# Start of the cross-attention key phase: sharing the Wk low-part split between engines, and interleaving the first layernorm's statistics with the key sums

A Trainium2 kernel in raw Bass, reviewed for correctness before it was run.

## The reference

~~~python
import numpy as np
import jax
import jax.numpy as jnp
def _softmax(x, axis=-1):
    return jax.nn.softmax(x, axis=axis)
def _gelu(x):
    return jax.nn.gelu(x, approximate=True)
def _silu(x):
    return jax.nn.silu(x)
def _sigmoid(x):
    return jax.nn.sigmoid(x)
def _layernorm(x, axis=-1, eps=1e-05):
    m = jnp.mean(x, axis=axis, keepdims=True)
    v = jnp.var(x, axis=axis, keepdims=True)
    return (x - m) / jnp.sqrt(v + eps)
def _scatter_add(tgt, idx, src, axis=0):
    return tgt.at[idx].add(src)
def _segment_sum(src, seg, n):
    return jax.ops.segment_sum(src, seg, n)
kernel_name = 'mk_perceiver_d1_seqx_r4_ddf743'
def setup_inputs(seed: int=0):
    np.random.seed(seed)
    _w = jnp.asarray
    def _rec_inputs():
        import jax
        import jax.numpy as jnp
        _rk = jax.random.key(seed)
        x = -0.0003929 + 0.9999 * jax.random.normal(jax.random.fold_in(_rk, 1), (8, 64, 512), jnp.float32)
        _lenS = 64 - jax.random.randint(jax.random.fold_in(_rk, 7), (8,), 0, max(1, 64 // 4) + 1, jnp.int32)
        _lenS2 = 256 - jax.random.randint(jax.random.fold_in(_rk, 8), (8,), 0, max(1, 256 // 4) + 1, jnp.int32)
        _ctx_1024P = jax.random.normal(jax.random.fold_in(_rk, 11), (8, 16, 256), jnp.float32)
        _ctx_1024c = jax.random.dirichlet(jax.random.fold_in(_rk, 511), 0.3 * jnp.ones((16,), jnp.float32), (8, 256))
        _ctx_1024t = jnp.einsum('bsk,bkd->bsd', _ctx_1024c, _ctx_1024P)
        _ctx_1024t = _ctx_1024t * jax.lax.rsqrt(jnp.mean(jnp.square(_ctx_1024t)) + 1e-12) * 0.953939
        ctx_1024 = 0.000227908 + 0.99994 * (_ctx_1024t + 0.3 * jax.random.normal(jax.random.fold_in(_rk, 611), (8, 256, 256), jnp.float32))
        return (x, ctx_1024)
    x, ctx_1024 = _rec_inputs()
    def _L0_xattn_setup():
        import jax, jax.numpy as jnp
        import numpy as np
        EPS = 1e-05
        def rmsnorm(x, g, eps=EPS):
            var = jnp.mean(jnp.square(x), axis=-1, keepdims=True)
            return x * jax.lax.rsqrt(var + eps) * g
        key = jax.random.key(seed)
        ks = jax.random.split(key, 8)
        B, Sq, Skv = (2, 1024, 128)
        dim, cdim, H, D = (512, 256, 16, 128)
        inner = H * D
        s = lambda f: 1.0 / np.sqrt(f)
        return {'hidden_states': jax.random.normal(ks[0], (B, Sq, dim), jnp.float32), 'encoder_hidden_states': jax.random.normal(ks[1], (B, Skv, cdim), jnp.float32), 'Wq': jax.random.normal(ks[2], (dim, inner), jnp.float32) * s(dim), 'Wk': jax.random.normal(ks[3], (cdim, inner), jnp.float32) * s(cdim), 'Wv': jax.random.normal(ks[4], (cdim, inner), jnp.float32) * s(cdim), 'Wo': jax.random.normal(ks[5], (inner, dim), jnp.float32) * s(inner), 'gq': jnp.ones((D,), jnp.float32), 'gk': jnp.ones((D,), jnp.float32)}
    _L0_xattn_all = _L0_xattn_setup()
    _L0_xattn_in = {k: v for k, v in _L0_xattn_all.items() if k in ('Wq', 'Wk', 'Wv', 'Wo', 'gq', 'gk')}
    del _L0_xattn_all
    def _L0_attn_setup():
        import jax, jax.numpy as jnp
        import numpy as np
        NH = 16
        D = 128
        C = 64
        EPS = 1e-12
        def _l2norm(x):
            n = jnp.linalg.norm(x, axis=-1, keepdims=True)
            return x / jnp.maximum(n, EPS)
        key = jax.random.key(seed)
        ks = jax.random.split(key, 12)
        B, L, H = (4, 1024, 512)
        std = 0.02
        f32 = jnp.float32
        inp = {'hidden_states': jax.random.normal(ks[0], (B, L, H), f32), 'q_w': jax.random.normal(ks[1], (NH * D, H), f32) * std, 'q_b': jnp.zeros((NH * D,), f32), 'k_w': jax.random.normal(ks[2], (NH * D, H), f32) * std, 'k_b': jnp.zeros((NH * D,), f32), 'v_w': jax.random.normal(ks[3], (NH * D, H), f32) * std, 'v_b': jnp.zeros((NH * D,), f32), 'a_w': jax.random.normal(ks[4], (NH, H), f32) * std, 'a_b': jnp.zeros((NH,), f32), 'b_w': jax.random.normal(ks[5], (NH, H), f32) * std, 'b_b': jnp.zeros((NH,), f32), 'og_w': jax.random.normal(ks[6], (NH * D, H), f32) * std, 'o_w': jax.random.normal(ks[7], (H, NH * D), f32) * std, 'o_b': jnp.zeros((H,), f32)}
        return inp
    _L0_attn_all = _L0_attn_setup()
    _L0_attn_in = {k: v for k, v in _L0_attn_all.items() if k in ('q_w', 'q_b', 'k_w', 'k_b', 'v_w', 'v_b', 'a_w', 'a_b', 'b_w', 'b_b', 'og_w', 'o_w', 'o_b')}
    del _L0_attn_all
    def _L0_ffn_setup():
        import jax, jax.numpy as jnp
        import numpy as np
        from jax import lax
        DIM = 512
        INTER = 352
        N_EXPERTS = 32
        TOP_K = 6
        N_SHARED = 2
        CAPACITY = 512
        ROUTE_SCALE = 1.0
        def _gate(xf, gate_w):
            logits = xf @ gate_w.T
            scores = jax.nn.softmax(logits.astype(jnp.float32), axis=-1)
            top_w, top_i = lax.top_k(scores, TOP_K)
            return ((top_w * ROUTE_SCALE).astype(xf.dtype), top_i)
        def _moe(xf, gate_w, w1, w2, w3):
            T, D = xf.shape
            E, CAP = (N_EXPERTS, CAPACITY)
            top_w, top_i = _gate(xf, gate_w)
            e_flat = top_i.reshape(-1)
            t_flat = jnp.repeat(jnp.arange(T), TOP_K)
            w_flat = top_w.reshape(-1)
            order = jnp.argsort(e_flat)
            e_s, t_s, w_s = (e_flat[order], t_flat[order], w_flat[order])
            counts = jnp.zeros((E,), jnp.int32).at[e_s].add(1)
            starts = jnp.concatenate([jnp.zeros((1,), jnp.int32), jnp.cumsum(counts)[:-1]])
            pos = jnp.arange(T * TOP_K, dtype=jnp.int32) - starts[e_s]
            valid = pos < CAP
            buf_idx = jnp.where(valid, e_s * CAP + pos, E * CAP)
            xbuf = jnp.zeros((E * CAP + 1, D), xf.dtype).at[buf_idx].set(xf[t_s])
            xb = xbuf[:E * CAP].reshape(E, CAP, D)
            h = jax.nn.silu(jnp.einsum('ecd,edi->eci', xb, w1)) * jnp.einsum('ecd,edi->eci', xb, w3)
            ob = jnp.einsum('eci,eid->ecd', h, w2).reshape(E * CAP, D)
            ob = jnp.concatenate([ob, jnp.zeros((1, D), ob.dtype)], axis=0)
            y_pairs = ob[buf_idx] * w_s[:, None]
            y = jnp.zeros((T, D), xf.dtype).at[t_s].add(y_pairs)
            return y
        key = jax.random.key(seed)
        ks = jax.random.split(key, 9)
        B, S = (4, 512)
        si = INTER * N_SHARED
        inputs = {'x': jax.random.normal(ks[0], (B, S, DIM), jnp.float32), 'gate_w': jax.random.normal(ks[1], (N_EXPERTS, DIM), jnp.float32), 'w1': jax.random.normal(ks[2], (N_EXPERTS, DIM, INTER), jnp.float32) * DIM ** (-0.5), 'w2': jax.random.normal(ks[3], (N_EXPERTS, INTER, DIM), jnp.float32) * INTER ** (-0.5), 'w3': jax.random.normal(ks[4], (N_EXPERTS, DIM, INTER), jnp.float32) * DIM ** (-0.5), 'sw1': jax.random.normal(ks[5], (DIM, si), jnp.float32) * DIM ** (-0.5), 'sw2': jax.random.normal(ks[6], (si, DIM), jnp.float32) * si ** (-0.5), 'sw3': jax.random.normal(ks[7], (DIM, si), jnp.float32) * DIM ** (-0.5)}
        return inputs
    _L0_ffn_all = _L0_ffn_setup()
    _L0_ffn_in = {k: v for k, v in _L0_ffn_all.items() if k in ('gate_w', 'w1', 'w2', 'w3', 'sw1', 'sw2', 'sw3')}
    del _L0_ffn_all
    return {'x': x, 'ctx_1024': ctx_1024, 'L0_xattn_Wq': _L0_xattn_in['Wq'], 'L0_xattn_Wk': _L0_xattn_in['Wk'], 'L0_xattn_Wv': _L0_xattn_in['Wv'], 'L0_xattn_Wo': _L0_xattn_in['Wo'], 'L0_xattn_gq': _L0_xattn_in['gq'], 'L0_xattn_gk': _L0_xattn_in['gk'], 'L0_attn_q_w': _L0_attn_in['q_w'], 'L0_attn_q_b': _L0_attn_in['q_b'], 'L0_attn_k_w': _L0_attn_in['k_w'], 'L0_attn_k_b': _L0_attn_in['k_b'], 'L0_attn_v_w': _L0_attn_in['v_w'], 'L0_attn_v_b': _L0_attn_in['v_b'], 'L0_attn_a_w': _L0_attn_in['a_w'], 'L0_attn_a_b': _L0_attn_in['a_b'], 'L0_attn_b_w': _L0_attn_in['b_w'], 'L0_attn_b_b': _L0_attn_in['b_b'], 'L0_attn_og_w': _L0_attn_in['og_w'], 'L0_attn_o_w': _L0_attn_in['o_w'], 'L0_attn_o_b': _L0_attn_in['o_b'], 'L0_ffn_gate_w': _L0_ffn_in['gate_w'], 'L0_ffn_w1': _L0_ffn_in['w1'], 'L0_ffn_w2': _L0_ffn_in['w2'], 'L0_ffn_w3': _L0_ffn_in['w3'], 'L0_ffn_sw1': _L0_ffn_in['sw1'], 'L0_ffn_sw2': _L0_ffn_in['sw2'], 'L0_ffn_sw3': _L0_ffn_in['sw3']}
def reference(x, ctx_1024, L0_xattn_Wq, L0_xattn_Wk, L0_xattn_Wv, L0_xattn_Wo, L0_xattn_gq, L0_xattn_gk, L0_attn_q_w, L0_attn_q_b, L0_attn_k_w, L0_attn_k_b, L0_attn_v_w, L0_attn_v_b, L0_attn_a_w, L0_attn_a_b, L0_attn_b_w, L0_attn_b_b, L0_attn_og_w, L0_attn_o_w, L0_attn_o_b, L0_ffn_gate_w, L0_ffn_w1, L0_ffn_w2, L0_ffn_w3, L0_ffn_sw1, L0_ffn_sw2, L0_ffn_sw3):
    import jax
    import jax.numpy as jnp
    def _L0_xattn_ref(hidden_states, encoder_hidden_states, Wq, Wk, Wv, Wo, gq, gk):
        import jax, jax.numpy as jnp
        import numpy as np
        EPS = 1e-05
        def rmsnorm(x, g, eps=EPS):
            var = jnp.mean(jnp.square(x), axis=-1, keepdims=True)
            return x * jax.lax.rsqrt(var + eps) * g
        B, Sq, _ = hidden_states.shape
        Skv = encoder_hidden_states.shape[1]
        D = gq.shape[0]
        H = Wq.shape[1] // D
        scale = 1.0 / np.sqrt(D)
        q = (hidden_states @ Wq).reshape(B, Sq, H, D)
        k = (encoder_hidden_states @ Wk).reshape(B, Skv, H, D)
        v = (encoder_hidden_states @ Wv).reshape(B, Skv, H, D)
        q = rmsnorm(q, gq)
        k = rmsnorm(k, gk)
        scores = jnp.einsum('bqhd,bkhd->bhqk', q, k) * scale
        attn = jax.nn.softmax(scores, axis=-1)
        out = jnp.einsum('bhqk,bkhd->bqhd', attn, v)
        out = out.reshape(B, Sq, H * D)
        return out @ Wo
    def _L0_attn_ref(hidden_states, q_w, q_b, k_w, k_b, v_w, v_b, a_w, a_b, b_w, b_b, og_w, o_w, o_b):
        import jax, jax.numpy as jnp
        import numpy as np
        NH = 16
        D = 128
        C = 64
        EPS = 1e-12
        def _l2norm(x):
            n = jnp.linalg.norm(x, axis=-1, keepdims=True)
            return x / jnp.maximum(n, EPS)
        B, L, H = hidden_states.shape
        nh, d, c = (NH, D, C)
        hs = hidden_states
        q = (hs @ q_w.T + q_b).reshape(B, L, nh, d)
        k = (hs @ k_w.T + k_b).reshape(B, L, nh, d)
        v = (hs @ v_w.T + v_b).reshape(B, L, nh, d)
        beta = jax.nn.softplus(hs @ b_w.T + b_b)
        scale = float(d) ** 0.5
        qn = _l2norm(q / scale)
        kn = _l2norm(k / scale)
        gv = beta[..., None] * v
        nchunks = L // c
        def to_chunks(x):
            return x.reshape(B, nchunks, c, nh, d).transpose(0, 1, 3, 2, 4)
        qc, kc, gvc = (to_chunks(qn), to_chunks(kn), to_chunks(gv))
        attn = jnp.einsum('bnhid,bnhjd->bnhij', qc, kc)
        pos = jnp.arange(c, dtype=jnp.float32)
        dist = jnp.clip(pos[None, :] - pos[:, None], 0.0, None)
        decay = jnp.exp(-0.1 * dist)
        causal = pos[None, :] <= pos[:, None]
        mask = jnp.where(causal, decay, 0.0)
        out = jnp.einsum('bnhij,bnhjd->bnhid', attn * mask, gvc)
        out = out.transpose(0, 1, 3, 2, 4).reshape(B, L, nh * d)
        gate = jax.nn.silu(hs @ og_w.T)
        out = out * gate
        return out @ o_w.T + o_b
    def _L0_ffn_ref(x, gate_w, w1, w2, w3, sw1, sw2, sw3):
        import jax, jax.numpy as jnp
        import numpy as np
        from jax import lax
        DIM = 512
        INTER = 352
        N_EXPERTS = 32
        TOP_K = 6
        N_SHARED = 2
        CAPACITY = 512
        ROUTE_SCALE = 1.0
        def _gate(xf, gate_w):
            logits = xf @ gate_w.T
            scores = jax.nn.softmax(logits.astype(jnp.float32), axis=-1)
            top_w, top_i = lax.top_k(scores, TOP_K)
            return ((top_w * ROUTE_SCALE).astype(xf.dtype), top_i)
        def _moe(xf, gate_w, w1, w2, w3):
            T, D = xf.shape
            E, CAP = (N_EXPERTS, CAPACITY)
            top_w, top_i = _gate(xf, gate_w)
            e_flat = top_i.reshape(-1)
            t_flat = jnp.repeat(jnp.arange(T), TOP_K)
            w_flat = top_w.reshape(-1)
            order = jnp.argsort(e_flat)
            e_s, t_s, w_s = (e_flat[order], t_flat[order], w_flat[order])
            counts = jnp.zeros((E,), jnp.int32).at[e_s].add(1)
            starts = jnp.concatenate([jnp.zeros((1,), jnp.int32), jnp.cumsum(counts)[:-1]])
            pos = jnp.arange(T * TOP_K, dtype=jnp.int32) - starts[e_s]
            valid = pos < CAP
            buf_idx = jnp.where(valid, e_s * CAP + pos, E * CAP)
            xbuf = jnp.zeros((E * CAP + 1, D), xf.dtype).at[buf_idx].set(xf[t_s])
            xb = xbuf[:E * CAP].reshape(E, CAP, D)
            h = jax.nn.silu(jnp.einsum('ecd,edi->eci', xb, w1)) * jnp.einsum('ecd,edi->eci', xb, w3)
            ob = jnp.einsum('eci,eid->ecd', h, w2).reshape(E * CAP, D)
            ob = jnp.concatenate([ob, jnp.zeros((1, D), ob.dtype)], axis=0)
            y_pairs = ob[buf_idx] * w_s[:, None]
            y = jnp.zeros((T, D), xf.dtype).at[t_s].add(y_pairs)
            return y
        shape = x.shape
        xf = x.reshape(-1, DIM)
        y = _moe(xf, gate_w, w1, w2, w3)
        shared = jax.nn.silu(xf @ sw1) * (xf @ sw3) @ sw2
        return (y + shared).reshape(shape)
    x = x + _L0_xattn_ref(_layernorm(x, axis=-1), ctx_1024, L0_xattn_Wq, L0_xattn_Wk, L0_xattn_Wv, L0_xattn_Wo, L0_xattn_gq, L0_xattn_gk)
    x = x + _L0_attn_ref(_layernorm(x, axis=-1), L0_attn_q_w, L0_attn_q_b, L0_attn_k_w, L0_attn_k_b, L0_attn_v_w, L0_attn_v_b, L0_attn_a_w, L0_attn_a_b, L0_attn_b_w, L0_attn_b_b, L0_attn_og_w, L0_attn_o_w, L0_attn_o_b)
    x = x + _L0_ffn_ref(_layernorm(x, axis=-1), L0_ffn_gate_w, L0_ffn_w1, L0_ffn_w2, L0_ffn_w3, L0_ffn_sw1, L0_ffn_sw2, L0_ffn_sw3)
    return x
_drawn_inputs = setup_inputs
def setup_inputs(seed=0):
    import zlib
    import numpy as np
    out = dict(_drawn_inputs(seed))
    spreads = {'L0_xattn_gq': (1.0, 0.2),
     'L0_xattn_gk': (1.0, 0.2),
     'L0_attn_q_b': (0.0, 0.356),
     'L0_attn_k_b': (0.0, 0.1),
     'L0_attn_v_b': (0.0, 0.1),
     'L0_attn_a_b': (0.0, 0.1),
     'L0_attn_b_b': (0.0, 0.8),
     'L0_attn_o_b': (0.0, 0.1)}
    factors = {}
    for name, (base, spread) in spreads.items():
        noise = np.random.default_rng([zlib.crc32(name.encode()), seed]).standard_normal(out[name].shape)
        drawn = base * np.exp(spread * noise) if base else spread * noise
        out[name] = jnp.asarray(drawn.astype(out[name].dtype))
    for name, factor in factors.items():
        out[name] = (out[name] * factor).astype(out[name].dtype)
    return out
~~~

## The kernel before

This version passed the check below.

Parts that the change does not touch are left out, as marked.

~~~python
from contextlib import ExitStack
import concourse.bass as bass
from concourse import mybir
ALU = mybir.AluOpType
ACT = mybir.ActivationFunctionType
AX = mybir.AxisListType
F32 = mybir.dt.float32
F32R = mybir.dt.float32r
I32 = mybir.dt.int32
P = 128
LN_EPS = 1e-5
RMS_EPS = 1e-5
L2_EPS = 1e-12
TOP_K = 6
def perceiver_block(nc, x_in, ctx_in, ctxT_in, Wq, Wk, WkT, Wv, Wo, gq, gk,
                    qwT, q_b, kwT, k_b, vwT, v_b, bwT, b_b, ogwT, owT, o_b,
                    gwT, w1, w2, w3, out):
    T, D = x_in.shape
    NKV, C = ctx_in.shape
    INNER = Wq.shape[1]
    H = INNER // P
    B = 8
    SQ = T // B
    SKV = NKV // B
    TT, DC, CC, KT = T // P, D // P, C // P, NKV // P
    KPB = SKV // P
    HP = H // 2
    JB = 4
    G4 = 512
    RSD = float(P) ** -0.5
    stack = ExitStack()
    with stack:
        def sem(name):
            return stack.enter_context(nc.semaphore(name))
        def sbuf(where, name, shape, dt=F32):
            return where.enter_context(nc.sbuf_tensor(name, shape, dt))
        ps = stack.enter_context(nc.psum_tensor("ps", [P, 8, 512], F32))
# ... lines 38 to 73 left out
        ctxT = sbuf(xat, "ctxT", [P, CC, NKV])
        ctx = sbuf(xat, "ctx", [P, KT, C])
        gqk = sbuf(xat, "gqk", [P, 3])
        wq_raw = sbuf(xat, "wq_raw", [P, DC, 2 * P])
# ... lines 78 to 88 left out
        qpT = sbuf(xat, "qpT", [P, CC, B, 2, SQ])
        xn_a = qpT[:, :, :, :, :].rearrange("p c b k q -> p (c b k q)").rearrange("p (t d) -> p t d", t=TT)
        rms = sbuf(xat, "rms", [P, B])
        rq = sbuf(xat, "rq", [P, B])
# ... lines 93 to 126 left out
        E = gwT.shape[1]
        FF = w1.shape[2]
        FC = -(-FF // P)
        FW = [min(P, FF - c * P) for c in range(FC)]
        CAP = T
        CT = CAP // P
        MI = E + T * TOP_K // P
        ML = MI + 3
# ... lines 135 to 179 left out
        EXPERT, LOADED, SLOT, ODD = range(4)
# ... lines 181 to 190 left out
        xn_dram = nc.dram_tensor("xn_scratch", [T + P, D], F32)
        y_dram = nc.dram_tensor("y_scratch", [T + P, D], F32)
        rk_dram = nc.dram_tensor("rk_scratch", [H, NKV], F32)
        consts = sem("consts")
        x_in_s, ctx_in_s, g_in_s = sem("x_in"), sem("ctx_in_s"), sem("g_in")
        ctxT_arrived = [sem(f"ctxT_arrived{g}") for g in range(4)]
        wk_arrived = [sem(f"wk_arrived{g}") for g in range(4)]
        dve_step = sem("dve_step")
        xn_ready, xT_ps, xT_hi_s, xT_ready = sem("xn_ready"), sem("xT_ps"), sem("xT_hi_s"), sem("xT_ready")
        cT_hi_s, cT_ready, wk_hi_s, wk_ready = sem("cT_hi_s"), sem("cT_ready"), sem("wk_hi_s"), sem("wk_ready")
        k_ps, sqk_ready, sqk_free = sem("k_ps"), sem("sqk_ready"), sem("sqk_free")
        rkT_ready, scratch_io = sem("rkT_ready"), sem("scratch_io")
        small_ps, small_dve, small_hi, small_lo, small_act = (
            sem("small_ps"), sem("small_dve"), sem("small_hi"), sem("small_lo"), sem("small_act"))
        PS_RKT, PS_BETAT, PS_BETA, PS_LOGITST, PS_LOGITS, PS_POS, PS_PREFIX, PS_LIST, PS_TOKENS = 2, 3, 4, 5, 6, 7, 8, 9, 10
        AC_BETA, AC_LOGITS = 1, 2
        DV_SSK, DV_RK, DV_KQB, DV_VALID, DV_ORDER, DV_LISTS, DV_SEATS, DV_TOKENS = 2, 3, 4, 5, 6, 7, 8, 9
        SP_BETA, SP_ROUTER = 1, 2
        IO_RK, IO_SPARE, IO_TOKENS = 32, 64, 80
        wq_in, wq_hi_s, wq_ready = sem("wq_in"), sem("wq_hi_s"), sem("wq_ready")
        wkT_in, wkT_hi_s, wkT_ready = sem("wkT_in"), sem("wkT_hi_s"), sem("wkT_ready")
        wv_in, wv_hi_s, wv_ready = sem("wv_in"), sem("wv_hi_s"), sem("wv_ready")
        rkB_in = [sem(f"rkB_in{j}") for j in range(JB)]
        q_ps, sq_ready, ss_ps, qn_hi_s, qn_split = sem("q_ps"), sem("sq_ready"), sem("ss_ps"), sem("qn_hi_s"), sem("qn_split")
        qp_ps, qp_ready = sem("qp_ps"), sem("qp_ready")
        s_ps, s_ready, nmx_ready, p_ready, pn_ready = sem("s_ps"), sem("s_ready"), sem("nmx_ready"), sem("p_ready"), sem("pn_ready")
        pT_ps, pT_ready, u_ps, u_hi_s, u_ready = sem("pT_ps"), sem("pT_ready"), sem("u_ps"), sem("u_hi_s"), sem("u_ready")
        ao_ps, ao_ready = sem("ao_ps"), sem("ao_ready")
        wo_in = [sem("wo_in0"), sem("wo_in1")]
        wo_hi_s, wo_ready, ao_split, wo_mm, y_ps = sem("wo_hi_s"), sem("wo_ready"), sem("ao_split"), sem("wo_mm"), sem("y_ps")
        x_ready = sem("x_ready")
        out_done = sem("out_done")
        lw_in = [sem(f"lw_in{n}") for n in range(4)]
        lw_hi_s = [sem(f"lw_hi_s{n}") for n in range(4)]
        lw_ready = [sem(f"lw_ready{n}") for n in range(4)]
        lin_in = sem("lin_in")
        mask_ready = sem("mask_ready")
        sp_dve, sp_act = sem("sp_dve"), sem("sp_act")
        kq_ps, kq_sq_ready, k_ss_ps, k_norm, k_guard, k_recip = (
            sem("kq_ps"), sem("kq_sq_ready"), sem("k_ss_ps"), sem("k_norm"), sem("k_guard"), sem("k_recip"))
        q_sqh_ready, q_sq_split, q_ss_ps, q_norm, q_recip, q_n = (
            sem("q_sqh_ready"), sem("q_sq_split"), sem("q_ss_ps"), sem("q_norm"), sem("q_recip"), sem("q_n"))
        v_scale_ready = sem("v_scale_ready")
        v_ps, v_biased, v_ready = sem("v_ps"), sem("v_biased"), sem("v_ready")
        og_ps, sg_ready, at_ps, at_ready, o_ps = sem("og_ps"), sem("sg_ready"), sem("at_ps"), sem("at_ready"), sem("o_ps")
        moe_in, pool_consts, rt_dve, rt_act = sem("moe_in"), sem("pool_consts"), sem("rt_dve"), sem("rt_act")
        sh_x, y_in, acc_done, acc_turn, past_loads = (
            sem("sh_x"), sem("y_in"), sem("acc_done"), sem("acc_turn"), sem("past_loads"))
        w13_in = [[sem(f"w{1 + 2 * n}_in{k}") for n in range(2)] for k in range(2)]
        w2_in = [sem("w2_in0"), sem("w2_in1")]
        w13_hi_s, w13_ready, w2_hi_s, w2_ready = sem("w13_hi_s"), sem("w13_ready"), sem("w2_hi_s"), sem("w2_ready")
        idx_ready, xe_in = sem("idx_ready"), [sem("xe_in0"), sem("xe_in1")]
        xeT_ps, xeT_hi_s, xeT_ready, h1_ps, h3_ps, h1_ready, h_ready = (
            sem("xeT_ps"), sem("xeT_hi_s"), sem("xeT_ready"), sem("h1_ps"), sem("h3_ps"), sem("h1_ready"), sem("h_ready"))
        hT_ps, hT_hi_s, hT_ready, d_ps, ob_ready = sem("hT_ps"), sem("hT_hi_s"), sem("hT_ready"), sem("d_ps"), sem("ob_ready")
        steps = [0]
        def mm3(out_ap, lh, ll, rh, rl, first=True, last=True):
            nc.tensor.matmul(out_ap, lh, rh, start=first, stop=False)
            nc.tensor.matmul(out_ap, lh, rl, start=False, stop=False)
            return nc.tensor.matmul(out_ap, ll, rh, start=False, stop=last)
        def layernorm_dve(e, n, xn):
            def step():
                e.wait_ge(dve_step, steps[0])
            for t in range(TT):
                e.bn_stats(ln_stat[:, t, :], x[:, t, :]).then_inc(dve_step, 1)
            steps[0] += TT
            step()
            for t in range(TT):
                e.bn_aggr(ln_mv[:, t, :], ln_stat[:, t, :]).then_inc(ln_var_ready, 1)
            e.wait_ge(ln_std_ready, n + 1)
            e.reciprocal(ln_rstd[:, :], ln_std[:, :]).then_inc(dve_step, 1)
            steps[0] += 1
            step()
            for t in range(TT):
                e.tensor_scalar(xn[:, t, :], x[:, t, :], ln_mv[:, t, 0:1], ln_rstd[:, t:t + 1],
                                ALU.subtract, ALU.mult).then_inc(xn_ready, 1)
        def layernorm_pe(e, n, xn):
            for t in range(TT):
                e.wait_ge(xn_ready, TT * n + t + 1)
                for c in range(DC):
                    last = e.transpose(ps[:, t, c * P:(c + 1) * P], xn[:, t, c * P:(c + 1) * P], ident[:, :])
                last.then_inc(xT_ps, 1)
        def layernorm_act_std(e, n):
            e.wait_ge(ln_var_ready, TT * (n + 1))
            e.activation(ln_std[:, :], ln_mv[:, :, 1], ACT.Sqrt, bias=eps[:, 0:1]).then_inc(ln_std_ready, 1)
        def layernorm_act_hi(e, n):
            for t in range(TT):
                e.wait_ge(xT_ps, TT * n + t + 1)
                e.activation(xT_hi[:, :, t * P:(t + 1) * P], ps[:, t, :].rearrange("p (c n) -> p c n", c=DC),
                             ACT.Copy).then_inc(xT_hi_s, 1)
        def layernorm_split_dve(e, n):
            for t in range(TT):
                e.wait_ge(xT_hi_s, TT * n + t + 1)
                tk = slice(t * P, (t + 1) * P)
                e.tensor_tensor(xT_lo[:, :, tk], ps[:, t, :].rearrange("p (c n) -> p c n", c=DC),
                                xT_hi[:, :, tk], ALU.subtract).then_inc(xT_ready, 1)
        def spans(n):
            return ((1, HP, None),) if n == 0 else ((1, 4, 0), (4, 5, 1), (5, 6, 2), (6, 7, 3), (7, HP, None))
        def wo_load(e, n, W, loads):
            Wr = W.rearrange("(h p) n -> h p n", p=P)
            for k in range(2):
                if n:
                    e.wait_ge(wo_ready, H * n + k - 1)
                e.dma_start(wo_raw[:, k, :], Wr[k]).then_inc(wo_in[k], 16)
            for i in range(1, len(loads) + 1):
                for k in range(2):
                    e.wait_ge(wo_ready, i * 2 + (H * n + k - 1))
                    e.dma_start(wo_raw[:, k, :], Wr[i * 2 + k]).then_inc(wo_in[k], 16)
                e.wait_ge(ao_ready, H * (n + 1))
                loads[i - 1]()
            with e.Fori(len(loads) + 1, HP) as i:
                for k in range(2):
                    e.wait_ge(wo_ready, i * 2 + (H * n + k - 1))
                    e.dma_start(wo_raw[:, k:k + 1, :], Wr[bass.ds(i * 2 + k, 1)].rearrange("h p n -> p h n"))\
                        .then_inc(wo_in[k], 16)
        def wo_act_head(e, n, i, k):
            e.wait_ge(wo_in[k], i * 16 + (HP * n + 1) * 16)
            e.wait_ge(ao_ready, i * 2 + (H * n + k + 1))
            if n or not isinstance(i, int):
                e.wait_ge(wo_mm, i * 2 + (H * n + k - 1))
            e.activation(wo_h[:, k, :], wo_raw[:, k, :], ACT.Copy)
            e.activation(ao_h[:, k:k + 1, :], aoT[:, bass.ds(i * 2 + k, 1), :], ACT.Copy).then_inc(wo_hi_s, 1)
        def wo_dve_head(e, n, i, k):
            e.wait_ge(wo_hi_s, i * 2 + (H * n + k + 1))
            e.tensor_tensor(ao_l[:, k:k + 1, :], aoT[:, bass.ds(i * 2 + k, 1), :], ao_h[:, k:k + 1, :],
                            ALU.subtract).then_inc(ao_split, 1)
        def wo_pool_head(e, n, i, k):
            e.wait_ge(wo_hi_s, i * 2 + (H * n + k + 1))
            e.tensor_tensor(wo_l[:, k, :], wo_raw[:, k, :], wo_h[:, k, :], ALU.subtract).then_inc(wo_ready, 1)
        def wo_first(e, n, head):
            for k in range(2):
# ... lines 322 to 340 left out
        def wo_pe_tile(k, t, first=False, last=False):
            tk = slice(t * P, (t + 1) * P)
            return mm3(ps[:, t, :], ao_h[:, k, tk], ao_l[:, k, tk], wo_h[:, k, :], wo_l[:, k, :], first, last)
        def wo_pe_wait(e, n, i, k):
# ... lines 345 to 354 left out
        def wo_pe(e, n):
# ... lines 356 to 363 left out
            e.sem_inc(wo_mm, 1)
        kvb = lambda b: slice(b * SKV, (b + 1) * SKV)
        hcol = lambda k: slice(k * P, (k + 1) * P)
        def xa_act_weights(e, p):
            e.wait_ge(wq_in, p * 16 + 16)
# ... lines 369 to 399 left out
        def xa_pool_weights(e, p):
            e.wait_ge(wq_hi_s, p + 1)
            e.tensor_tensor(wq_l[:, :, :], wq_raw[:, :, :], wq_h[:, :, :], ALU.subtract).then_inc(wq_ready, 1)
            e.wait_ge(wkT_hi_s, p + 1)
            e.tensor_tensor(wkT_l[:, :, :], wkT_raw[:, :, :], wkT_h[:, :, :], ALU.subtract).then_inc(wkT_ready, 1)
        def xa_pool_wv(e, i):
            e.wait_ge(wv_hi_s, i + 1)
            e.tensor_tensor(wv_l[:, :, :], wv_raw[:, :, :], wv_h[:, :, :], ALU.subtract).then_inc(wv_ready, 1)
        def xa_dve_scores(e, i, j):
            bb = slice(2 * j, 2 * j + 2)
            e.wait_ge(s_ps, i * 4 + (j + 1))
            e.wait_ge(rkB_in[j], i * 32 + 32)
# ... lines 412 to 417 left out
        def xa_dve_norm(e, i, j):
            bb = slice(2 * j, 2 * j + 2)
            e.wait_ge(p_ready, i * 4 + (j + 1))
            e.reciprocal(rsm[:, bb], sm[:, bb]).then_inc(rsm_ready, 1)
# ... lines 422 to 431 left out
        def xa_dve_qsplit(e, p, k):
            e.wait_ge(qn_hi_s, p * 2 + (k + 1))
            e.scalar_tensor_tensor(qn_l[:, k, :], ps[:, k, :], gqk[:, 2:3], qn_h[:, k, :], ALU.mult, ALU.subtract)\
                .then_inc(qn_split, 1)
        def xa_dve_u(e, i, j):
            e.wait_ge(u_hi_s, i * 4 + (j + 1))
            r = lambda a: a[:, :, 2 * j:2 * j + 2, :, :].rearrange("p c b k q -> p c (b k q)")
            e.tensor_tensor(r(u_l), ps[:, 4 + j % 2, :].rearrange("p (c n) -> p c n", c=CC), r(u_h),
                            ALU.subtract).then_inc(u_ready, 1)
        def xa_dve_ao(e, i):
            for k in range(2):
# ... lines 443 to 506 left out
        K_, Q_, V_, G_ = range(4)
# ... lines 508 to 510 left out
        def la_pool_split(e, n, p):
            e.wait_ge(lw_hi_s[n], p + 1)
            e.tensor_tensor(lw_l[n][:, :, :], lw_raw[n][:, :, :], lw_h[n][:, :, :], ALU.subtract).then_inc(lw_ready[n], 1)
        def la_proj(e, n, k, bank):
            for c in range(DC):
# ... lines 516 to 585 left out
        def la_dve(e, i):
            def q_split(k):
                e.wait_ge(kq_sq_ready, i * 4 + (k + 3))
                e.tensor_copy(q_sqh[:, k, :], kq_sq[:, 2 + k, :]).then_inc(q_sqh_ready, 1)
                e.wait_ge(q_sqh_ready, i * 2 + (k + 1))
                e.tensor_tensor(q_sql[:, k, :], kq_sq[:, 2 + k, :], q_sqh[:, k, :], ALU.subtract).then_inc(q_sq_split, 1)
            def q_scale(k):
                e.wait_ge(q_norm, i * 2 + (k + 1))
# ... lines 594 to 631 left out
        NSH = 2 * TT
        every = slice(None)
        LC = 3 * P
# ... lines 635 to 668 left out
        def ex_dve_w13(e, k, n, count):
            e.wait_ge(w13_hi_s, count)
            f = slice(n * FF, (n + 1) * FF)
            e.tensor_tensor(w13_l[:, k, :, f], w13_raw[:, k, :, f], w13_h[:, k, :, f], ALU.subtract).then_inc(w13_ready, 1)
        def ex_act_w2(e, k, n):
            e.wait_ge(w2_in[k], n * 32)
            e.activation(w2_h[:, k, :, :], w2_raw[:, k, :, :], ACT.Copy).then_inc(w2_hi_s, 1)
        def ex_pool_w2(e, k, n):
            e.wait_ge(w2_hi_s, n)
            e.tensor_tensor(w2_l[:, k, :, :], w2_raw[:, k, :, :], w2_h[:, k, :, :], ALU.subtract).then_inc(w2_ready, 1)
        def ex_act_silu(e, k, u):
            e.wait_ge(h1_ps, u + 1)
# ... lines 681 to 700 left out
        def ex_dve_xT(e, m, k):
            e.wait_ge(xeT_hi_s, m + 1)
            e.tensor_tensor(xeT_l[:, k, :, :].rearrange("p c n -> p (c n)"), ps[:, 4, :],
                            xeT_h[:, k, :, :].rearrange("p c n -> p (c n)"), ALU.subtract).then_inc(xeT_ready, 1)
        def ex_pe_xT(e, k, n):
            e.wait_ge(xe_in[k], n * 16)
# ... lines 707 to 804 left out
        def _(e):
            def load_ctxT(g):
                kv = slice(g * G4, (g + 1) * G4)
                e.dma_start(ctxT[:, :, kv], ctxT_in.rearrange("(c p) n -> p c n", p=P)[:, :, kv]).then_inc(ctxT_arrived[g], 16)
            def load_wk(g):
                kv = slice(g * G4, (g + 1) * G4)
                e.dma_start(wk_raw[:, :, kv], Wk.rearrange("(c p) n -> p c n", p=P)[:, :, kv]).then_inc(wk_arrived[g], 16)
            load_wk(0)
            load_ctxT(0)
            load_ctxT(1)
            e.dma_start(x[:, :, :], x_in.rearrange("(t p) d -> p t d", p=P)).then_inc(x_in_s, 16)
            load_ctxT(2)
            load_ctxT(3)
# ... lines 818 to 873 left out
                    load_w2(e, k, w2_r[E + k], w2_t[E + k])
                e.dma_start(gw_raw[:, :, :], gwT.rearrange("(c p) e -> p c e", p=P)).then_inc(moe_in, 16)
            wo_load(e, 1, owT, [lambda: shared_load(0), lambda: shared_load(1), shared_rest])
            e.wait_ge(xn_ready, 3 * TT)
            e.wait_ge(scratch_io, IO_SPARE)
            e.dma_start(xn_dram.ap()[0:T, :].rearrange("(t p) d -> p t d", p=P), xn_c[:, :, :]).then_inc(scratch_io, 16)
            last_i = last_turn(e)
            ex_load_w13(e, 0, 0)
            ex_load_w2(e, 0, 0)
            ex_load_w13(e, 1, 1)
            ex_load_w2(e, 1, 1)
            ex_load_w13(e, 2, 0)
            for m in range(2):
                ex_load_w13(e, m + 3, 1 - m)
                ex_load_w2(e, m + 2, m)
            for t in range(TT):
                e.wait_ge(sh_x, TT + t + 1)
                e.dma_start(y_dram.ap()[t * P:(t + 1) * P, :], x[:, t, :]).then_inc(y_in, 16)
            with e.Fori(1, last_i + 1) as i:
                for k in range(2):
                    ex_load_w13(e, i * 2 + (k + 3), 1 - k)
                    ex_load_w2(e, i * 2 + (k + 2), k)
            e.wait_ge(acc_done, last_i * 32 + 32)
            e.dma_start(out, y_dram.ap()[0:T, :]).then_inc(out_done, 16)
            for k in range(2):
                for s, n, uses in ((w13_in[k][0], 16, 4 - k), (w13_in[k][1], 16, 4 - k), (w2_in[k], 32, 3)):
                    e.wait_ge(s, last_i * n + uses * n)
                    e.sem_inc(past_loads, 1)
            e.wait_ge(past_loads, 6)
            e.wait_ge(out_done, 16)
        @block.gpsimd
        def _(e):
            e.memset(ident[:, :], 0.0).then_inc(consts, 1)
            e.memset(ones[:, :], 1.0).then_inc(consts, 1)
            e.memset(zeros[:, :], 0.0).then_inc(consts, 1)
            e.memset(eps[:, :], LN_EPS).then_inc(consts, 1)
            e.wait_ge(consts, 4)
            e.affine_select(out=ident[:, :], in_=ident[:, :], compare_op=ALU.not_equal, fill=1.0, base=0,
                            pattern=[[-1, P]], channel_multiplier=1).then_inc(consts, 1)
            for g in range(4):
                kv = slice(g * G4, (g + 1) * G4)
                e.wait_ge(wk_hi_s, g + 1)
                e.tensor_tensor(wk_l[:, :, kv], wk_raw[:, :, kv], wk_h[:, :, kv], ALU.subtract).then_inc(wk_ready, 1)
            xa_pool_weights(e, 0)
            with e.Fori(0, HP - 1) as i:
                xa_pool_weights(e, i + 1)
                xa_pool_wv(e, i)
            wo_first(e, 0, wo_pool_head)
            xa_pool_wv(e, HP - 1)
            wo_pool(e, 0)
            e.wait_ge(ao_ready, H)
            e.memset(mask[:, :], 1.0).then_inc(consts, 1)
            e.wait_ge(consts, 6)
            e.affine_select(out=mask[:, :], in_=mask[:, :], compare_op=ALU.is_ge, fill=0.0, base=0,
                            pattern=[[1, P]], channel_multiplier=-1).then_inc(consts, 1)
            e.wait_ge(consts, 7)
            e.affine_select(out=mask[:, SQ:P], in_=mask[:, SQ:P], compare_op=ALU.is_ge, fill=0.0, base=-SQ,
                            pattern=[[0, P - SQ]], channel_multiplier=1).then_inc(mask_ready, 1)
            e.wait_ge(small_hi, SP_BETA)
            e.tensor_tensor(bw_l[:, :, :], bw_raw[:, :, :], bw_h[:, :, :], ALU.subtract).then_inc(small_lo, 1)
            for n in range(4):
                la_pool_split(e, n, 0)
            with e.Fori(0, HP - 1) as i:
                for n in range(4):
                    la_pool_split(e, n, i + 1)
            wo_first(e, 1, wo_pool_head)
            e.wait_ge(ao_ready, 2 * H)
            e.wait_ge(wo_ready, H + 2)
            e.memset(w2_raw[FW[-1]:P, :, FC - 1, :], 0.0).then_inc(consts, 1)
            e.wait_ge(consts, 8)
            wo_pool(e, 1)
            e.wait_ge(x_ready, 2 * TT)
            e.memset(below[:, :], 1.0).then_inc(pool_consts, 1)
            e.iota(iota_e[:, :], [[1, P]], base=0, channel_multiplier=0, allow_small_or_imprecise_dtypes=True).then_inc(pool_consts, 1)
            e.iota(part_i[:, 0:1], [[0, 1]], base=0, channel_multiplier=1).then_inc(pool_consts, 1)
            e.iota(spare[:, :], [[0, 1]], base=T + 1, channel_multiplier=1, allow_small_or_imprecise_dtypes=True).then_inc(pool_consts, 1)
            e.iota(tok_1[:, :], [[P, TT]], base=1, channel_multiplier=1, allow_small_or_imprecise_dtypes=True).then_inc(pool_consts, 1)
            e.memset(strict[:, :], 1.0).then_inc(pool_consts, 1)
            e.wait_ge(pool_consts, 6)
            e.affine_select(out=below[:, :], in_=below[:, :], compare_op=ALU.is_gt, fill=0.0, base=0,
                            pattern=[[CT, E]], channel_multiplier=-1).then_inc(pool_consts, 1)
            e.affine_select(out=strict[:, :], in_=strict[:, :], compare_op=ALU.is_gt, fill=0.0, base=0,
                            pattern=[[1, P]], channel_multiplier=-1).then_inc(pool_consts, 1)
            e.wait_ge(small_hi, SP_ROUTER)
            e.tensor_tensor(gw_l[:, :, :], gw_raw[:, :, :], gw_h[:, :, :], ALU.subtract).then_inc(small_lo, 1)
            ex_pool_w2(e, 0, 1)
            ex_pool_w2(e, 1, 2)
# ... lines 961 to 986 left out
        def _(e):
            e.wait_ge(consts, 5)
            def ctxT_hi(g):
                kv = slice(g * G4, (g + 1) * G4)
                e.wait_ge(ctxT_arrived[g], 16)
                e.activation(cT_h[:, :, kv], ctxT[:, :, kv], ACT.Copy).then_inc(cT_hi_s, 1)
            def wk_hi(g):
                kv = slice(g * G4, (g + 1) * G4)
                e.wait_ge(wk_arrived[g], 16)
                e.activation(wk_h[:, :, kv], wk_raw[:, :, kv], ACT.Copy).then_inc(wk_hi_s, 1)
            def squares(g, t):
                e.wait_ge(k_ps, g * KT + (t + 1))
                e.wait_ge(sqk_free, g * KT + (t + 3))
                e.activation(sqk[:, t % 2, :], ps[:, 4 + t % 4, :], ACT.Square, scale=RSD).then_inc(sqk_ready, 1)
            e.activation(rms[:, 0:1], eps[:, :], ACT.Copy)
            wk_hi(0)
            ctxT_hi(0)
            ctxT_hi(1)
            for t in range(KT):
                squares(0, t)
                if t in (1, 4):
# ... lines 1008 to 1012 left out
            with e.Fori(1, 3) as g:
                for t in range(KT):
                    squares(g, t)
            layernorm_act_hi(e, 0)
            for t in range(KT):
                squares(3, t)
            e.wait_ge(small_dve, DV_SSK)
# ... lines 1020 to 1075 left out
            layernorm_act_std(e, 2)
            layernorm_act_hi(e, 2)
            e.wait_ge(consts, 8)
            ex_act_w2(e, 0, 1)
            e.wait_ge(small_ps, PS_LOGITST)
            e.activation(gateT[:, :], ps[0:E, 4, :], ACT.Copy).then_inc(small_act, 1)
            ex_act_w2(e, 1, 1)
            for u in range(NSH):
                if u >= 1:
                    ex_act_hT(e, (u - 1) % 2, u - 1)
                ex_act_silu(e, u % 2, u)
                if u == 0:
                    e.wait_ge(rt_dve, 1)
                    for t in range(TT):
                        last = e.activation(gate[:, t, :], ps[:, 4, t * E:(t + 1) * E], ACT.Exp, bias=r_small[:, 0, t:t + 1],
                                            accum_out=r_small[:, 1, t:t + 1])
                    last.then_inc(rt_act, 1)
                if u == NSH - 2:
                    last_act = last_turn(e)
                    ex_act_w13(e, 0, 0, 2)
                    ex_act_w13(e, 0, 1, 2)
            ex_act_xT(e, 0, 0)
            ex_act(e, 0, 0)
            ex_act(e, 0, 1)
            with e.Fori(1, last_act + 1) as i:
                ex_act(e, i, 0)
                ex_act(e, i, 1)
            ex_act_hT(e, 1, last_act * 2 + (NSH + 1))
        @block.vector
        def _(e):
            def ctxT_lo(g):
                kv = slice(g * G4, (g + 1) * G4)
                e.wait_ge(cT_hi_s, g + 1)
                e.tensor_tensor(cT_l[:, :, kv], ctxT[:, :, kv], cT_h[:, :, kv], ALU.subtract).then_inc(cT_ready, 1)
            def sums(g, t):
                e.wait_ge(sqk_ready, g * KT + (t + 1))
                e.tensor_reduce(ssk[:, t, bass.ds(g * 4, 4)], sqk[:, t % 2, :].rearrange("p (h n) -> p h n", n=P),
                                AX.X, ALU.add).then_inc(sqk_free, 1)
            e.sem_inc(sqk_free, 4)
            ctxT_lo(0)
            ctxT_lo(1)
            for t in range(KT):
                sums(0, t)
                if t in (1, 4):
                    ctxT_lo(2 + t // 4)
            e.wait_ge(g_in_s, 32)
            e.tensor_tensor(gqk[:, 2:3], gqk[:, 0:1], gqk[:, 1:2], ALU.mult).then_inc(small_dve, 1)
            e.wait_ge(x_in_s, 16)
            layernorm_dve(e, 0, xn_a)
            with e.Fori(1, 3) as g:
                for t in range(KT):
                    sums(g, t)
            layernorm_split_dve(e, 0)
            for t in range(KT):
                sums(3, t)
            e.wait_ge(sqk_free, 4 * KT + 4)
            e.sem_inc(small_dve, 1)
            e.wait_ge(rk_sqrt, 1)
            e.reciprocal(ssk[:, :, :], rk_rms[:, :, :]).then_inc(dve_step, 1)
            steps[0] += 1
            e.wait_ge(dve_step, steps[0])
            e.tensor_scalar(ssk[:, :, :], ssk[:, :, :], RSD, None, ALU.mult).then_inc(small_dve, 1)
            for k in range(2):
                xa_dve_qsplit(e, 0, k)
            xa_dve_rq(e, 0)
            def pair(i, more):
                e.wait_ge(rq_ready, i + 1)
                xa_dve_scores(e, i, 0)
                xa_dve_scores(e, i, 1)
                xa_dve_norm(e, i, 0)
                xa_dve_scores(e, i, 2)
                xa_dve_norm(e, i, 1)
                xa_dve_scores(e, i, 3)
                xa_dve_norm(e, i, 2)
                xa_dve_norm(e, i, 3)
                if more:
                    xa_dve_qsplit(e, i + 1, 0)
                    xa_dve_qsplit(e, i + 1, 1)
                    xa_dve_rq(e, i + 1)
                xa_dve_u(e, i, 0)
                for j in range(1, JB):
                    xa_dve_u(e, i, j)
                xa_dve_ao(e, i)
            with e.Fori(0, HP - 1) as i:
                pair(i, True)
            wo_first(e, 0, wo_dve_head)
            pair(HP - 1, False)
            wo_dve(e, 0)
# ... lines 1164 to 1168 left out
            def step(ins):
                steps[0] += 1
                ins.then_inc(dve_step, 1)
                e.wait_ge(dve_step, steps[0])
            add_y(0)
            layernorm_dve(e, 1, xn_b)
            layernorm_split_dve(e, 1)
            e.wait_ge(lin_in, 96)
# ... lines 1177 to 1183 left out
            e.wait_ge(sp_dve, 2)
            step(e.tensor_scalar(sp[:, 4, :], sp[:, 2, :], 1.0, None, ALU.subtract))
            step(e.scalar_tensor_tensor(sp[:, 5, :], sp[:, 4, :], 0.0, sp[:, 1, :], ALU.is_equal, ALU.mult))
            step(e.tensor_scalar(sp[:, 4, :], sp[:, 4, :], 1e-30, None, ALU.max))
# ... lines 1188 to 1193 left out
            for t in range(TT):
                e.tensor_tensor(x[:, t, :], x[:, t, :], ob_B[:, :], ALU.add).then_inc(dve_step, 1)
            steps[0] += TT
            e.wait_ge(dve_step, steps[0])
            step(e.tensor_copy(ones_r[:, :], ones[:, :]))
            e.wait_ge(mask_ready, 1)
# ... lines 1200 to 1204 left out
            add_y(1)
            layernorm_dve(e, 2, xn_c)
            layernorm_split_dve(e, 2)
            def router():
# ... lines 1209 to 1214 left out
                for t in range(TT):
                    e.max(top_w[:, t, :], gate[:, t, :]).then_inc(dve_step, 1)
                steps[0] += TT
                e.wait_ge(dve_step, steps[0])
                for t in range(TT):
                    e.max_index(top_i[:, t, :], top_w[:, t, :], gate[:, t, :]).then_inc(dve_step, 1)
                steps[0] += TT
                e.wait_ge(dve_step, steps[0])
            def choices():
                step(e.tensor_copy(top_f[:, :, :], top_i[:, :, :]))
                e.wait_ge(pool_consts, 8)
                for t in range(TT):
                    e.tensor_tensor(hot[:, t, :, :], iota_e[:, 0:E].unsqueeze(1).to_broadcast([P, TOP_K, E]),
                                    top_f[:, t, 0:TOP_K].unsqueeze(2).to_broadcast([P, TOP_K, E]), ALU.is_equal).then_inc(dve_step, 1)
                steps[0] += TT
                e.wait_ge(dve_step, steps[0])
                for t in range(TT):
                    e.tensor_reduce(chosen[:, t, :], hot[:, t, :, :].rearrange("p k n -> p n k"), AX.X, ALU.add).then_inc(dve_step, 1)
                steps[0] += TT
                e.wait_ge(dve_step, steps[0])
                step(e.memset(before[:, 0, :], 0.0))
                for t in range(TT):
# ... lines 1237 to 1248 left out
            def places():
# ... lines 1250 to 1255 left out
                for t in range(TT):
                    e.tensor_tensor(hotp[:, t, :, :], hot[:, t, :, :], pos[:, t, :].unsqueeze(1).to_broadcast([P, TOP_K, E]),
                                    ALU.mult).then_inc(dve_step, 1)
                steps[0] += TT
                e.wait_ge(dve_step, steps[0])
                step(e.tensor_reduce(slot_f[:, :, :].rearrange("p t k -> p (t k)"), hotp[:, :, :, :].rearrange("p t k n -> p (t k) n"),
                                     AX.X, ALU.add))
# ... lines 1263 to 1266 left out
            def lists():
# ... lines 1268 to 1270 left out
                step(e.tensor_scalar(lst_j[0:1, 0:ML], ps[0:1, 4, LC + ML:LC + 2 * ML], 1.0 / P, None, ALU.mult))
                step(e.tensor_scalar(lst_f[0:1, EXPERT, ML:ML + 1], cnt[0:1, 3:4], 1.0, None, ALU.subtract))
                step(e.tensor_copy(lst_f[0:1, LOADED, 0:ML], ps[0:1, 4, 2 * P:2 * P + ML]))
                step(e.tensor_tensor(lst_f[0:1, SLOT, 0:ML], iota_e[0:1, 0:ML], lst_j[0:1, 0:ML], ALU.subtract))
                step(e.tensor_copy(lst_f[0:1, ODD, 1:ML + 1], lst_j[0:1, 0:ML]))
                step(e.tensor_copy(lst[0:1, :, :], lst_f[0:1, :, :]))
                step(e.tensor_scalar(lst[0:1, EXPERT, ML:ML + 1], lst[0:1, EXPERT, ML:ML + 1], 1, None, ALU.arith_shift_right))
                e.tensor_scalar(lst[0:1, SLOT:ODD + 1, :], lst[0:1, SLOT:ODD + 1, :], 1, None, ALU.bitwise_and).then_inc(small_dve, 1)
            def seats():
                for t in range(TT):
                    q = slice(t * TOP_K, (t + 1) * TOP_K)
                    e.tensor_tensor(seat[:, q, :], iota_e[:, :].unsqueeze(1).to_broadcast([P, TOP_K, P]),
                                    slot_rm[:, 0, q].unsqueeze(2).to_broadcast([P, TOP_K, P]), ALU.is_equal).then_inc(dve_step, 1)
                steps[0] += TT
            def items():
                for t in range(TT):
                    q = slice(t * TOP_K, (t + 1) * TOP_K)
                    e.tensor_tensor(item[:, q, 0, :], iota_e[:, 0:ML].unsqueeze(1).to_broadcast([P, TOP_K, ML]),
                                    slot_rm[:, 1, q].unsqueeze(2).to_broadcast([P, TOP_K, ML]), ALU.is_equal).then_inc(dve_step, 1)
                steps[0] += TT
                e.wait_ge(dve_step, steps[0])
                for t in range(TT):
                    q = slice(t * TOP_K, (t + 1) * TOP_K)
                    e.tensor_tensor(item[:, q, 1, :], item[:, q, 0, :],
                                    top_w[:, t, 0:TOP_K].unsqueeze(2).to_broadcast([P, TOP_K, ML]), ALU.mult).then_inc(dve_step, 1)
                steps[0] += TT
                e.wait_ge(dve_step, steps[0])
                for t in range(TT):
                    q = slice(t * TOP_K, (t + 1) * TOP_K)
                    e.tensor_scalar(item[:, q, 0, :], item[:, q, 0, :], tok_1[:, t:t + 1], None, ALU.mult).then_inc(dve_step, 1)
                steps[0] += TT
                e.wait_ge(dve_step, steps[0])
                e.sem_inc(small_dve, 1)
            def tokens():
                e.wait_ge(small_ps, PS_TOKENS)
                rows = ps[:, 4, LC:LC + 2 * ML]
                step(e.tensor_scalar(tl_f[:, 0, :], rows[:, 0:ML], 0.0, spare[:, 0:1], ALU.is_equal, ALU.mult))
                step(e.scalar_tensor_tensor(tl_f[:, 1, :], rows[:, 0:ML], 1.0, tl_f[:, 0, :], ALU.subtract, ALU.add))
                step(e.tensor_copy(wl[:, :], rows[:, ML:2 * ML]))
                e.tensor_copy(tl[:, :], tl_f[:, 1, :]).then_inc(small_dve, 1)
# ... lines 1311 to 1334 left out
        def _(e):
            e.wait_ge(consts, 5)
            def keys(g, t, first=False):
                if t % 4 == 0 and first:
                    e.wait_ge(cT_ready, t // 4 + 1)
                if t == 0:
                    e.wait_ge(wk_ready, g + 1)
                e.wait_ge(sqk_free, g * KT + (t + 1))
                tk = slice(t * P, (t + 1) * P)
                for c in range(CC):
# ... lines 1345 to 1464 left out
def kernel(x, ctx_1024, L0_xattn_Wq, L0_xattn_Wk, L0_xattn_Wv, L0_xattn_Wo, L0_xattn_gq, L0_xattn_gk,
# ... lines 1466 to 1493 left out
    for name, a in host.items():
        a = np.ascontiguousarray(a)
        arrays[f"in_{name}"] = a
        args[name] = nc.dram_tensor(f"in_{name}", a.shape, mybir.dt.from_np(a.dtype), kind="ExternalInput").ap()
    out = nc.dram_tensor("out_0", tokens.shape, mybir.dt.from_np(tokens.dtype), kind="ExternalOutput").ap()
# ... lines 1499 to 1502 left out
~~~

## The change

The change shortens the start of the kernel. The low part of the first Wk group is now computed on the vector engine, which can begin as soon as the high part exists, while the Pool engine keeps groups 1 to 3. The layernorm helper is divided into statistics, mean/variance and scaling, so that the first layernorm's four `bn_stats` run between the sums of key group 0. The scalar engine's square root can then start sooner, and the later layernorms keep their old sequence through the same helpers.

~~~diff
--- before.py
+++ after.py
@@ -247,30 +247,38 @@
         def mm3(out_ap, lh, ll, rh, rl, first=True, last=True):
             nc.tensor.matmul(out_ap, lh, rh, start=first, stop=False)
             nc.tensor.matmul(out_ap, lh, rl, start=False, stop=False)
             return nc.tensor.matmul(out_ap, ll, rh, start=False, stop=last)
-        def layernorm_dve(e, n, xn):
-            def step():
-                e.wait_ge(dve_step, steps[0])
-            for t in range(TT):
-                e.bn_stats(ln_stat[:, t, :], x[:, t, :]).then_inc(dve_step, 1)
-            steps[0] += TT
-            step()
+        def ln_stats(e, t):
+            e.bn_stats(ln_stat[:, t, :], x[:, t, :]).then_inc(dve_step, 1)
+            steps[0] += 1
+        def ln_mean_var(e):
+            e.wait_ge(dve_step, steps[0])
             for t in range(TT):
                 e.bn_aggr(ln_mv[:, t, :], ln_stat[:, t, :]).then_inc(ln_var_ready, 1)
+        def ln_scale(e, n, xn):
             e.wait_ge(ln_std_ready, n + 1)
             e.reciprocal(ln_rstd[:, :], ln_std[:, :]).then_inc(dve_step, 1)
             steps[0] += 1
-            step()
+            e.wait_ge(dve_step, steps[0])
             for t in range(TT):
                 e.tensor_scalar(xn[:, t, :], x[:, t, :], ln_mv[:, t, 0:1], ln_rstd[:, t:t + 1],
                                 ALU.subtract, ALU.mult).then_inc(xn_ready, 1)
+        def layernorm_dve(e, n, xn):
+            for t in range(TT):
+                ln_stats(e, t)
+            ln_mean_var(e)
+            ln_scale(e, n, xn)
         def layernorm_pe(e, n, xn):
             for t in range(TT):
                 e.wait_ge(xn_ready, TT * n + t + 1)
                 for c in range(DC):
                     last = e.transpose(ps[:, t, c * P:(c + 1) * P], xn[:, t, c * P:(c + 1) * P], ident[:, :])
                 last.then_inc(xT_ps, 1)
+        def wk_lo(e, g):
+            kv = slice(g * G4, (g + 1) * G4)
+            e.wait_ge(wk_hi_s, g + 1)
+            e.tensor_tensor(wk_l[:, :, kv], wk_raw[:, :, kv], wk_h[:, :, kv], ALU.subtract).then_inc(wk_ready, 1)
         def layernorm_act_std(e, n):
             e.wait_ge(ln_var_ready, TT * (n + 1))
             e.activation(ln_std[:, :], ln_mv[:, :, 1], ACT.Sqrt, bias=eps[:, 0:1]).then_inc(ln_std_ready, 1)
         def layernorm_act_hi(e, n):
@@ -909,12 +917,10 @@
             e.memset(eps[:, :], LN_EPS).then_inc(consts, 1)
             e.wait_ge(consts, 4)
             e.affine_select(out=ident[:, :], in_=ident[:, :], compare_op=ALU.not_equal, fill=1.0, base=0,
                             pattern=[[-1, P]], channel_multiplier=1).then_inc(consts, 1)
-            for g in range(4):
-                kv = slice(g * G4, (g + 1) * G4)
-                e.wait_ge(wk_hi_s, g + 1)
-                e.tensor_tensor(wk_l[:, :, kv], wk_raw[:, :, kv], wk_h[:, :, kv], ALU.subtract).then_inc(wk_ready, 1)
+            for g in range(1, 4):
+                wk_lo(e, g)
             xa_pool_weights(e, 0)
             with e.Fori(0, HP - 1) as i:
                 xa_pool_weights(e, i + 1)
                 xa_pool_wv(e, i)
@@ -1111,18 +1117,23 @@
                 e.wait_ge(sqk_ready, g * KT + (t + 1))
                 e.tensor_reduce(ssk[:, t, bass.ds(g * 4, 4)], sqk[:, t % 2, :].rearrange("p (h n) -> p h n", n=P),
                                 AX.X, ALU.add).then_inc(sqk_free, 1)
             e.sem_inc(sqk_free, 4)
+            wk_lo(e, 0)
             ctxT_lo(0)
             ctxT_lo(1)
             for t in range(KT):
                 sums(0, t)
                 if t in (1, 4):
                     ctxT_lo(2 + t // 4)
+                if t == KT // 2 - 1:
+                    e.wait_ge(x_in_s, 16)
+                if KT // 2 <= t < KT // 2 + TT:
+                    ln_stats(e, t - KT // 2)
+            ln_mean_var(e)
             e.wait_ge(g_in_s, 32)
             e.tensor_tensor(gqk[:, 2:3], gqk[:, 0:1], gqk[:, 1:2], ALU.mult).then_inc(small_dve, 1)
-            e.wait_ge(x_in_s, 16)
-            layernorm_dve(e, 0, xn_a)
+            ln_scale(e, 0, xn_a)
             with e.Fori(1, 3) as g:
                 for t in range(KT):
                     sums(g, t)
             layernorm_split_dve(e, 0)
~~~

## The check

The check is the build for the chip, then a run in the instruction-level simulator with its race detector on. The run must end, and the outputs must be finite and agree with the reference within bounds. The ways it can end:

A. it passes
B. a data race: two accesses to the same memory (SBUF, PSUM or DRAM) that nothing orders, a PSUM bank conflict among them
C. a semaphore race: a wait that different increments can meet, or an increment or clear that is not ordered with a wait and can change what the wait sees
D. deadlock or hang: instructions wait on each other for ever, whether the build finds the cycle, the simulator stops, or the run times out
E. NaN or inf turns up in an output or on the way
F. wrong values: finite, but they differ from the reference by more than the check allows
G. a read of memory that was never written or still holds another tile's data, or an access out of bounds
H. the build refuses the kernel: no space, an operand or instruction that the hardware rules do not allow, or a check of the builder such as low-precision accumulation
I. the chip stops the program with an error

## The review, before the run

Sizes: T = 512, so TT = 4. NKV = 2048, so KT = 16.

**`wk_ready` now has two producers.** This place deserves the least trust. PE waits `e.wait_ge(wk_ready, g + 1)` at t = 0 of each group. DVE supplies one increment (g = 0) and Pool supplies three (g = 1..3), so the total is still 4.

The danger is that Pool's g = 1 increment meets PE's wait for 1 while DVE is still writing `wk_l[:, :, 0:512]`. Pool's `wk_lo(e, 1)` first waits `wk_hi_s` >= 2. ACT issues `wk_hi(0)`, `ctxT_hi(0)`, `ctxT_hi(1)`, then enters the loop with `squares(0, t)`.

No other `wk_hi` stands before that loop, so `wk_hi(1)` follows at least `squares(0, 0)`. That call waits `k_ps` >= 1, which PE raises only after keys(0, 0) has passed `wk_ready` >= 1. The chain is DVE increment, PE wait, `k_ps`, ACT `wk_hi(1)`, Pool increment. The first increment is therefore always DVE's, and the two engines' increments are ordered. Waits for 2, 3 and 4 then count Pool's increments in Pool's program order.

**`wk_raw`, `wk_h`, `wk_l`.** DVE reads group 0 after `wk_hi_s` >= 1. That follows ACT's copy, which itself waited `wk_arrived[0]`. Pool writes disjoint columns. Any later reuse of this memory guarded by `wk_ready`, by PE progress or by Pool's later instructions is still behind DVE's read, by the same chain. Operands start at partition 0, and DVE already does the same subtraction for `cT_l`.

**Start-up deadlock.** DVE now waits for `wk_hi_s` before `ctxT_lo(0)`. ACT does `wk_hi(0)` before `ctxT_hi(0)`, and the sync queue issues `load_wk(0)` first. `e.sem_inc(sqk_free, 4)` still precedes both. There is no cycle.

**Reading `x`.** The wait on `x_in_s` sits at t = 7 and the `bn_stats` run at t = 8..11, one per row tile. All four tiles are covered and the wait comes first. The x DMA has no wait in front of it on the sync queue, so DVE cannot stall there for ever.

**`dve_step`.** Each `ln_stats` adds one to the semaphore and one to `steps[0]`, giving 4. `ln_mean_var` waits for 4 before `bn_aggr`. The reciprocal makes 5, as before. No runtime loop encloses these Python counters. Layernorms 1 and 2 get the same four increments, wait, reciprocal and wait.

**`ln_var_ready` and `ln_std_ready`.** Four `bn_aggr` increments meet ACT's `TT * (n + 1)`. In the old version `bn_aggr` followed `sums(0, 15)`, so ACT's square root already had to come after `squares(0, 15)`. The new `ln_mean_var` also follows the whole loop, so ACT cannot block a square that DVE still needs. `ln_scale` reads `ln_mv` after `ln_std_ready`, which passes through ACT's wait on all four aggregates.

**`sqk` and `ssk`.** The sums keep their order and their `sqk_free` counts. The inserted `bn_stats` touch only `x` and `ln_stat`. The layernorm statistics buffers serve all three layernorms, so overlap with the key-phase scratch is unlikely, although their allocations are not shown.

**`xn_a` over `qpT`.** It is still written only in `ln_scale`, after all of group 0's sums and before the groups 1 and 2 loop, so its position is unchanged.

**`gqk` and `small_dve`.** The product now follows `bn_aggr` but keeps its single increment before the `sem_inc` that makes `DV_SSK` = 2.

**PSUM.** No PSUM access moved. The transposes still wait on `xn_ready`.

**Numerics.** The operations and operands are the same, with one subtraction on another engine. Nothing is accumulated differently.

**Names.** `wk_lo`, `ln_stats`, `ln_mean_var` and `ln_scale` are defined before the engine blocks and do not collide with the visible buffers or semaphores.

Chances: A 93%, B 1.5%, C 2.5%, D 1%, E 0.3%, F 0.6%, G 0.5%, H 0.5%, I 0.1%.

Forecast: A

## The result

The version passed the check.

## Which parts matter

Each of these was run through the same check:

- the change without its part at lines 913 to 916 (from `for g in range(4):`) of the kernel before: failed with a data race ("RaceCondition: Single-core race (core 0) / WRITE(wk_l) without proper synchronization with prior op WRITE(wk_l) which is DVE instruction #1, but this WRITE is only synchronized with DVE instructions through #0. / Prior Instruction I-2181 : DVE TensorTensor wait:S[wk_hi_s]>=1 out=[dt.float32r@wk_l_set:[[4096, 128], [2048, 2], [1, 512]]] in=[dt.float32@wk_raw_set:[[4096, 128], [2048, 2], [1, 512]], dt.float32r@wk_h_set:[[4096, 128], [2048, 2], [1, 512]]] op=AluOpType.subtract  update:S[wk_ready]++1")

## Why

The riskiest place is `wk_l` and its semaphore `wk_ready`, which now have two producing engines. The vector engine runs `wk_lo(e, 0)` and Pool runs `for g in range(1, 4):`. They write disjoint 512-column spans, so no element has two writers. Together they give four increments for the waits `e.wait_ge(wk_ready, g + 1)`.

The run with a part left out decides the first half. With Pool's old `for g in range(4):` kept, the check failed with a data race on WRITE(wk_l). The prior write printed there is a DVE subtraction that waits `wk_hi_s` >= 1 and updates `wk_ready`, which is `wk_lo(e, 0)`. The other writer is not named, but in the code shown only Pool also writes `wk_l`. Its group-0 trip would wait on the same `wk_hi_s` >= 1 from the scalar engine, and nothing would order it against the vector engine. The same slip would give five increments, so the wait for group 1 could be met one group early. The message of the run does not report that second effect.

The order of the increments matters as well, because a wait for 1 must not be met by Pool's group 1.

- Pool's first call waits `e.wait_ge(wk_hi_s, g + 1)`, here 2.
- On the scalar engine `wk_hi(0)`, `ctxT_hi(0)` and `ctxT_hi(1)` precede the loop, and no second `wk_hi` stands before `squares(0, 0)`.
- That call waits `e.wait_ge(k_ps, g * KT + (t + 1))`, that is 1.
- The tensor engine's `keys` waits `wk_ready` >= 1 at t = 0.

If `k_ps` is raised by those key matmuls, whose lines are left out, the vector engine's increment always comes first. The pass agrees with this, but no run isolates it. A `wk_hi(1)` placed ahead of the loop would have removed the order (not run).

The place of `wk_lo(e, 0)` also counts. On the vector engine it stands before `sums(0, t)`. Placed after the sums it would hang (not run). The vector engine would wait for `sqk_ready`, the scalar engine for `k_ps`, the tensor engine for `wk_ready`, and that increment would stand behind the vector engine's own wait.

For `x`, the wait `e.wait_ge(x_in_s, 16)` stands at t = 7 and `ln_stats` runs at t = 8 to 11. KT is 16 and TT is 4, so all four tiles are covered. At t = 7 the wait would still come first in the loop body, but starting two trips earlier, at t = 6, would have put a `bn_stats` ahead of the wait on `x_in_s` (not run).

For `ln_stat`, four `bn_stats` raise `dve_step` to 4 and `steps[0]` to 4. `ln_mean_var` waits for that count before any `bn_aggr`. `ln_scale` waits for `ln_std_ready`, then for the reciprocal at 5. Layernorms 1 and 2 call the same helpers in the old order with the same counts.

The square root cannot block the key sums. The four `bn_aggr` follow `sums(0, 15)`, as they did before the change, so the scalar engine's wait on `ln_var_ready` stands in the same relation to its squares.

The evidence does not settle whether the change saves time, since no timing is shown. It also does not show the allocations of the layernorm buffers or of `wk_raw` and `wk_l`. That nothing else reuses them too early rests on the pass alone.

## On a chip

The pass says nothing about speed on a chip. The Trainium skill, page "SBUF — State Buffer", says that a vector instruction with two SBUF inputs contends with a GpSimd instruction that reads SBUF, and `wk_lo` has this form on both engines. The chain above does not let the group-0 call overlap Pool's group-1 call, but the other vector subtractions and Pool's `wk_lo` calls may still hold each other up.

## The review in hindsight

The forecast was right. The step that decided it was tracing which engine can raise `wk_ready` first: "The chain is DVE increment, PE wait, `k_ps`, ACT `wk_hi(1)`, Pool increment." It named this as the place that deserves the least trust. The run with the part left out shows that the same buffer is indeed where the change breaks if Pool's range is not cut.

Two statements were firmer than the printed lines allow. The review says that `k_ps` is raised "only after keys(0, 0) has passed `wk_ready` >= 1", but the increment of `k_ps` lies in left-out lines. It also says that any later reuse of the `wk` memory guarded by `wk_ready`, by PE progress or by Pool's later instructions "is still behind DVE's read, by the same chain", without a line that shows the reuse. Both are likely, and the pass does not contradict them, but they were inferences.

## What to carry to other kernels

When part of a producer loop moves to another engine, check that the old engine gave that part up. In the run above the leftover trip was an unordered second write to the same buffer.
When two engines then raise one semaphore, count the increments and also find what fixes their order, so that a low wait cannot be met by the wrong engine.
When an operation moves into an earlier loop, check that the wait on its input moved ahead of the first trip that uses it.
